# A change to a kernel

A Trainium2 kernel in raw Bass. Each change is traced through the code before it is run; then its result is given, and at the end why.

## The inputs

From the reference program:

~~~python
kernel_name = 'mk_seq_preln_d2_jaxref_r8_1d0784'
~~~

The reference program's inputs, by name, type and shape:

~~~text
L0_attn_x: float32 [2, 1024, 128]
L0_attn_Wq: float32 [128, 128]
L0_attn_Wk: float32 [128, 128]
L0_attn_Wv: float32 [128, 128]
L0_attn_Wo: float32 [128, 128]
L0_attn_W_gamma: float32 [16]
L0_attn_b_gamma: float32 [16]
L0_attn_W_lambda: float32 [16]
L0_attn_b_lambda: float32 [16]
L0_ffn_router_w: float32 [16, 128]
L0_ffn_bias: float32 [16]
L0_ffn_gate_w: float32 [16, 128, 128]
L0_ffn_up_w: float32 [16, 128, 128]
L0_ffn_down_w: float32 [16, 128, 128]
L0_ffn_sh_gate_w: float32 [128, 256]
L0_ffn_sh_up_w: float32 [128, 256]
L0_ffn_sh_down_w: float32 [256, 128]
L1_attn_A: float32 [128, 128]
L1_attn_B: float32 [128, 128]
L1_attn_C: float32 [128, 128]
L1_attn_gamma: float32 [128]
L1_attn_beta: float32 [128]
L1_ffn_q_w: float32 [128, 128]
L1_ffn_q_b: float32 [128]
L1_ffn_k_w: float32 [128, 64]
L1_ffn_k_b: float32 [64]
L1_ffn_v_w: float32 [128, 64]
L1_ffn_v_b: float32 [64]
L1_ffn_o_w: float32 [128, 128]
L1_ffn_o_b: float32 [128]
L1_ffn_router_w: float32 [128, 8]
L1_ffn_router_b: float32 [8]
L1_ffn_w1: float32 [8, 128, 256]
L1_ffn_b1: float32 [8, 256]
L1_ffn_w2: float32 [8, 256, 128]
L1_ffn_b2: float32 [8, 128]
~~~

## The kernel

This version passes the check below. Parts that the changes do not touch are left out, as marked.

~~~python
from contextlib import ExitStack
import concourse.bass as bass
from concourse import mybir
F32 = mybir.dt.float32
I32 = mybir.dt.int32
F16 = mybir.dt.float16
BF16 = mybir.dt.bfloat16
ALU = mybir.AluOpType
ACT = mybir.ActivationFunctionType
AX = mybir.AxisListType.X
B, T, D = 2, 1024, 128
P = 128
NT = B * T // P
TB = T // P
CH = 512
NC = B * T // CH
# ... lines 17 to 19 left out
H3, KPH = 16, 4
LAT = H3 * KPH
E1, TOPK = 8, 2
HG = 4
NHG = H3 // HG
# ... lines 25 to 28 left out
    def __init__(self, eng, sem, base=0):
        self.eng, self.sem, self.base, self.n = eng, sem, base, 0
# ... lines 31 to 40 left out
        link(nc.vector.scalar_tensor_tensor(out=t, in0=x, scalar=-0.5, in1=t, op0=ALU.mult, op1=ALU.mult))
        link(nc.vector.scalar_tensor_tensor(out=y, in0=t, scalar=1.5, in1=y, op0=ALU.add, op1=ALU.mult))
# ... lines 43 to 50 left out
    link(nc.vector.scalar_tensor_tensor(out=cv, in0=dif, scalar=0.25, in1=cv, op0=ALU.mult, op1=ALU.add))
    rsqrt(nc, link, rstd, cv, dif)
def layer_norm(nc, link, dst, src, stats, small, done, n=NT):
    for i in range(n):
        ins = nc.vector.bn_stats(stats[:, i, :], src[:, i, :])
# ... lines 56 to 60 left out
def build(nc, a, out, stage):
    ctx = ExitStack()
    with ctx:
        def sb(name, shape, dt=F32):
            return ctx.enter_context(nc.sbuf_tensor(name, shape, dt))
        def sem(name):
            return ctx.enter_context(nc.semaphore(name))
        banks = ctx.enter_context(nc.psum_tensor("banks", [P, 8, 512], F32))
        ps = [banks[:, i, :] for i in range(8)]
# ... lines 70 to 94 left out
def scoped(nc, own):
    def sb(name, shape, dt=F32):
        return own.enter_context(nc.sbuf_tensor(name, shape, dt))
    def sem(name):
        return own.enter_context(nc.semaphore(name))
    return sb, sem
def gated_recurrence(nc, own, a, m, g, ps):
    sb, sem = scoped(nc, own)
    x, xn, xT, stats, small, ident = (m[k] for k in ("x", "xn", "xT", "stats", "small", "ident"))
# ... lines 104 to 117 left out
    S = sb("S", [P, 2, T])
# ... lines 119 to 126 left out
    k_ps, w_done, S_done, qS_done, o_ps = (sem("a_" + n) for n in ("kps", "w", "S", "qS", "o"))
    def spread(gate):
        return gate.rearrange("p i (h o) -> p (i h) o", o=1).broadcast_to([P, NT * H1, DK])
    with nc.Block() as block:
        @block.sync
        def _(sp):
# ... lines 133 to 135 left out
            for k, name in enumerate(("W_gamma", "b_gamma", "W_lambda", "b_lambda")):
                src = a[name].rearrange("(o h) -> o h", o=1)
# ... lines 138 to 166 left out
        def _(pool):
            pool.wait_ge(ld_w, 48)
            for j in range(DK):
                src = wT[:, 1, j::DK].rearrange("p (h o) -> p h o", o=1).broadcast_to([P, H1, DK])
# ... lines 171 to 182 left out
        def _(pe):
# ... lines 184 to 200 left out
            for c in range(NC):
# ... lines 202 to 207 left out
                for k in range(2):
                    for i in range(4):
                        mm = nc.tensor.transpose(ps[2 * (c % 2) + k][:, P * i:P * i + P],
# ... lines 211 to 217 left out
            def key_column(n):
                if n >= 2:
                    pe.wait_ge(w_done, n - 1)
                for h in range(2):
                    c = T * (n // DK) + CH * h
                    mm = nc.tensor.matmul(ps[2 * (n % 2) + h][:], wk_rep[:, n % DK, :], xT[:, c:c + CH],
# ... lines 224 to 226 left out
            for n in range(B * DK):
# ... lines 228 to 231 left out
                for i in range(TB):
                    mm = nc.tensor.matmul(ps[4 + 2 * b + i // 4][:, P * (i % 4):P * (i % 4) + P],
# ... lines 234 to 237 left out
        def _(ve):
# ... lines 239 to 258 left out
            for k in range(2):
                link(nc.vector.tensor_tensor(gat[:, k], s1[:], bc(2 * k), ALU.mult))
                ins = nc.vector.tensor_tensor(gat[:, k], gat[:, k], bc(2 * k + 1), ALU.add)
# ... lines 262 to 278 left out
            for n in range(B * DK):
                b = n // DK
                ve.wait_ge(k_ps, n + 1)
                for h in range(2):
                    ins = nc.vector.tensor_tensor(w[:, n % 2, CH * h:CH * h + CH],
# ... lines 284 to 297 left out
def turn_tiles(nc, eng, ps, src, ident, ready, turned, first=0):
# ... lines 299 to 301 left out
def grouped_experts(nc, own, a, m, g, ps):
    sb, sem = scoped(nc, own)
    x, xn, xT, stats, small, ident = (m[k] for k in ("x", "xn", "xT", "stats", "small", "ident"))
    wt = sb("b_wt", [P, 2, 3, D])
    rw = sb("b_rw", [P, E0])
    bias = sb("b_bias", [P, E0])
# ... lines 308 to 318 left out
    ld_c, ld_w = sem("b_ld_c"), [sem("b_ld_w0"), sem("b_ld_w1")]
# ... lines 320 to 324 left out
    with nc.Block() as block:
        @block.sync
        def _(sp):
# ... lines 328 to 336 left out
            with nc.sync.Fori(1, W0 // 2) as f:
                for k in range(2):
                    sp.wait_ge(y_ps, f * (2 * NC) + (k - 1) * NC)
                    sp.dma_start(wt[:, k].rearrange("p m c -> p (m c)"),
                                 w[k, bass.ds(f, 1)].rearrange("o r c -> r (o c)")).then_inc(ld_w[k], 16)
        @block.scalar
        def _(act):
            for c in range(NC):
                act.wait_ge(xT_ps, 4 * c + 4)
                nc.scalar.copy(xT[:, CH * c:CH * c + CH], ps[c][:]).then_inc(xT_done, 1)
# ... lines 347 to 356 left out
        def _(pe):
            turn_tiles(nc, pe, ps, xn, ident, xn_done, xT_ps)
            pe.wait_ge(ld_c, 64)
            pe.wait_ge(xT_done, NC)
            for i in range(NT):
                mm = nc.tensor.matmul(ps[4][:, E0 * i:E0 * i + E0], xT[:, P * i:P * i + P], rw[:], start=True, stop=True)
            mm.then_inc(logit, 1)
# ... lines 364 to 370 left out
            def down(k, e, c):
                pe.wait_ge(hu_done, e * NC + (c + 3))
                pe.wait_ge(acc_done, e * NC + (c + 1))
                for i in range(4):
                    mm = nc.tensor.matmul(ps[4 + c % 2][:, P * i:P * i + P], act_[:, c, P * i:P * i + P],
                                          wt[:, k, 2, :], start=True, stop=True)
                mm.then_inc(y_ps, 1)
# ... lines 378 to 391 left out
        def _(ve):
# ... lines 393 to 428 left out
            def silu(e, c):
                ve.wait_ge(th_done, e * NC + (c + 1))
                nc.vector.scalar_tensor_tensor(out=act_[:, c, :], in0=th[:, c % 2, :], scalar=1.0, in1=ps[c % 2][:],
                                               op0=ALU.add, op1=ALU.mult).then_inc(gtmp, 1)
                ve.wait_ge(u_ps, e * NC + (c + 1))
                ve.wait_ge(gtmp, e * NC + (c + 1))
                nc.vector.tensor_tensor(act_[:, c, :], act_[:, c, :], ps[2 + c % 2][:], ALU.mult).then_inc(hu_done, 1)
            def accumulate(e, c):
                ve.wait_ge(y_ps, e * NC + (c + 1))
                for i in range(4 * c, 4 * c + 4):
                    ins = nc.vector.scalar_tensor_tensor(out=x[:, i, :], in0=ps[4 + c % 2][:, P * (i % 4):P * (i % 4) + P],
                                                         scalar=comb[:, i, bass.ds(e, 1)], in1=x[:, i, :],
                                                         op0=ALU.mult, op1=ALU.add)
                ins.then_inc(acc_done, 1)
# ... lines 443 to 462 left out
def gelu_recurrence(nc, own, a, m, g, ps):
    sb, sem = scoped(nc, own)
    x, xn, xT, stats, small, ident = (m[k] for k in ("x", "xn", "xT", "stats", "small", "ident"))
# ... lines 466 to 475 left out
    ld_w, dve, xn_done, xT_ps, xT_done = (sem("c_" + n) for n in ("ldw", "dve", "xn", "xT_ps", "xT"))
    zero, split, h1_done, hf_done, h2_done, z_ps, kept = (sem("c_" + n) for n in
                                                         ("zero", "split", "h1", "hf", "h2", "z", "kept"))
    y_ps, nrm, out_done = sem("c_y"), sem("c_nrm"), sem("c_out")
    xs = xT[:].rearrange("p (b t) -> p t b", b=B)
    with nc.Block() as block:
        @block.sync
        def _(sp):
            for k, name in enumerate(("AT", "BT", "CT")):
                sp.dma_start(wABC[:, k, :], a[name]).then_inc(ld_w, 16)
            for k, name in enumerate(("gamma", "beta")):
                sp.dma_start(gb[:, k, :], a[name].rearrange("(o e) -> o e", o=1).broadcast_to([P, D])).then_inc(ld_w, 16)
        @block.scalar
        def _(act):
            for c in range(NC):
                act.wait_ge(xT_ps, 4 * c + 4)
                nc.scalar.copy(xT[:, CH * c:CH * c + CH], ps[c][:]).then_inc(xT_done, 1)
            nc.scalar.preload_act_table(ACT.Gelu)
            with nc.scalar.Fori(0, T // RING) as r:
                for s in range(RING):
                    if s % HALF == 0:
                        act.wait_ge(kept, r * 2 + (s // HALF + 1))
                    z = ps[4 + 2 * (s // HALF) + s % 2][:, B * (s % HALF // 2):B * (s % HALF // 2) + B]
# ... lines 499 to 502 left out
        def _(pool):
            nc.gpsimd.memset(hall[:, 0, 0:2], 0.0).then_inc(kept, 2)
            with nc.gpsimd.Fori(0, T // RING) as r:
                for k in range(2):
                    pool.wait_ge(hf_done, r * RING + HALF * (k + 1))
                    nc.gpsimd.tensor_copy(hall[:, :, bass.ds(r * RING + k * HALF, HALF)],
                                          hf[:, HALF * k:HALF * k + HALF, :].rearrange("p t b -> p b t")).then_inc(kept, 1)
        @block.tensor
        def _(pe):
# ... lines 512 to 514 left out
            pe.wait_ge(split, 1)
            def inputs(k, par, t0):
                nc.tensor.matmul(ps[4 + 2 * k + par][:, 0:HALF], wABC[:, 1, :], xs[:, bass.ds(t0, HALF // 2, step=2), :],
                                 start=True, stop=True, skip_group_check=True)
            with nc.tensor.Fori(0, T // RING) as r:
                inputs(0, 0, r * RING)
                inputs(0, 1, r * RING + 1)
                for s in range(RING):
                    prev = (s - 1) % RING
                    z = ps[4 + 2 * (s // HALF) + s % 2][:, B * (s % HALF // 2):B * (s % HALF // 2) + B]
                    pe.wait_ge(h1_done, r * RING + (s + 1))
                    nc.tensor.matmul(z, A12[:, 1, :], h1[:, prev, :], start=False, stop=True, skip_group_check=True)
                    nc.tensor.matmul(z, A12[:, 0, :], h1[:, prev, :], start=False, stop=True, skip_group_check=True)
                    pe.wait_ge(h2_done, r * RING + (s + 1))
                    nc.tensor.matmul(z, A12[:, 0, :], h2[:, prev, :], start=False, stop=True,
                                     skip_group_check=True).then_inc(z_ps, 1)
                    if s in (4, 5):
                        inputs(1, s % 2, r * RING + (HALF + s % 2))
            for i in range(NT):
                if i == 0:
                    pe.wait_ge(kept, T // HALF + 2)
                hp = hall[:].rearrange("p b t -> p (b t)")[:, P * i:P * i + P]
                nc.tensor.matmul(ps[i // 4][:, P * (i % 4):P * (i % 4) + P], hp, wABC[:, 2, :],
                                 start=True, stop=True).then_inc(y_ps, 1)
        @block.vector
        def _(ve):
            link = Chain(ve, dve)
            nc.vector.memset(h1[:, RING - 1, :], 0.0).then_inc(h1_done, 1)
            nc.vector.memset(h2[:, RING - 1, :], 0.0).then_inc(h2_done, 1)
            nc.vector.memset(hf[:, RING - 1, :], 0.0).then_inc(zero, 2)
            layer_norm(nc, link, xn, x, stats, small, xn_done)
            ve.wait_ge(ld_w, 80)
            link(nc.vector.tensor_scalar(wABC[:, 0:2], wABC[:, 0:2], ZSCALE, None, ALU.mult))
            link(nc.vector.tensor_copy(A12[:, 0, :], wABC[:, 0, :]))
            link(nc.vector.tensor_copy(A1f[:], A12[:, 0, :]))
            nc.vector.tensor_tensor(A12[:, 1, :], wABC[:, 0, :], A1f[:], ALU.subtract).then_inc(split, 1)
            with nc.vector.Fori(0, T // RING) as r:
                for s in range(RING):
                    ve.wait_ge(hf_done, r * RING + (s + 1))
                    nc.vector.tensor_tensor(h2[:, s, :], hf[:, s, :], h1[:, s, :], ALU.subtract).then_inc(h2_done, 1)
            for i in range(NT):
                ve.wait_ge(y_ps, i + 1 if i % 4 else i + 4)
                ins = nc.vector.bn_stats(stats[:, i, :], ps[i // 4][:, P * (i % 4):P * (i % 4) + P])
            link(ins)
            ln_moments(nc, link, stats, small)
            for i in range(NT):
                ins = nc.vector.tensor_scalar(xn[:, i, :], ps[i // 4][:, P * (i % 4):P * (i % 4) + P],
                                              small[:, 0, i:i + 1], small[:, 1, i:i + 1], ALU.subtract, ALU.mult)
            link(ins)
            whole = lambda k: gb[:, k, :].rearrange("p (o e) -> p o e", o=1).broadcast_to([P, NT, D])
            link(nc.vector.tensor_tensor(xn[:], xn[:], whole(0), ALU.mult))
            link(nc.vector.tensor_tensor(xn[:], xn[:], whole(1), ALU.add))
            link(nc.vector.tensor_tensor(x[:], x[:], xn[:], ALU.add))
def attention_experts(nc, own, a, m, g, ps):
    sb, sem = scoped(nc, own)
    mla = sb("d_mla", [P, B * T])
    with ExitStack() as inner:
        attention(nc, inner, a, m, g, ps, mla)
    gelu_experts(nc, own, a, m, g, ps, mla)
PARTS = 3
# ... lines 575 to 582 stand in the diff
    for h in range(H3):
        for t, parts in enumerate(TERMS):
            for side in range(2):
                for k in range(KPH):
                    sel[side, h, k, h // HG, side, parts[side], h % HG, t * KPH + k] = 1
    return sel.reshape(P, NHG * 2 * PARTS * P)
def attention(nc, own, a, m, g, ps, mla):
    sb, sem = scoped(nc, own)
    x, xn, xT, stats, small, ident = (m[k] for k in ("x", "xn", "xT", "stats", "small", "ident"))
    banks = m["banks"]
    wqk = sb("d_wqk", [P, P])
    wv = sb("d_wv", [P, LAT])
    wo = sb("d_wo", [LAT, D])
    col = sb("d_col", [P, 3 + HG])
    vb = sb("d_vb", [P, LAT])
    sel = sb("d_sel", [P, NHG, 2, PARTS, P], BF16)
# ... lines 599 to 627 stand in the diff
            sp.dma_start(wqk[:], a["wqk"]).then_inc(ld_c, 16)
            sp.dma_start(wv[:], a["wv1"]).then_inc(ld_c, 16)
            sp.dma_start(wo[:], a["wo1"]).then_inc(ld_c, 16)
            sp.dma_start(col[:, 0:1], a["bqk"].rearrange("(p o) -> p o", o=1)).then_inc(ld_c, 16)
            sp.dma_start(col[:, 1:2], a["ob1"].rearrange("(p o) -> p o", o=1)).then_inc(ld_c, 16)
            sp.dma_start(col[:, 2:3 + HG], a["rows"]).then_inc(ld_c, 16)
            sp.dma_start(vb[:], a["vb1"].rearrange("(o e) -> o e", o=1).broadcast_to([P, LAT])).then_inc(ld_c, 16)
            sp.dma_start(sel[:].rearrange("p g s k c -> p (g s k c)"), a["sel"]).then_inc(ld_c, 16)
            sp.dma_start(idb[:], a["identb"]).then_inc(ld_c, 16)
        LOADS = 16 * 9
        @block.scalar
        def _(act):
            for c in range(NC):
                act.wait_ge(xT_ps, 4 * c + 4)
                nc.scalar.copy(xT[:, CH * c:CH * c + CH], ps[c][:]).then_inc(xT_done, 1)
            act.wait_ge(ld_c, LOADS)
            for c in range(NC):
# ... lines 645 to 682 stand in the diff
            for c in range(NC):
                act.wait_ge(mla_ps, c + 1)
                nc.scalar.activation(mla[:, CH * c:CH * c + CH], ps[4 + c][:], ACT.Identity, bias=col[:, 1:2]).then_inc(fin, 1)
        @block.gpsimd
        def _(pool):
            nc.gpsimd.memset(vs[:], 1.0).then_inc(vs_done, 1)
# ... lines 689 to 706 stand in the diff
            pe.wait_ge(ld_c, LOADS)
            for c in range(NC):
                pe.wait_ge(xT_done, c + 1)
                nc.tensor.matmul(ps[4 + c][:], wqk[:], xT[:, CH * c:CH * c + CH], start=True, stop=True).then_inc(qk_ps, 1)
# ... lines 711 to 813 stand in the diff
                pe.wait_ge(aoT_done, c + 1)
                nc.tensor.matmul(ps[4 + c][:], wo[:], aoT[:, CH * c:CH * c + CH], start=True, stop=True).then_inc(mla_ps, 1)
# ... lines 816 to 880 stand in the diff
    x, ident = m["x"], m["ident"]
    wt = sb("e_wt", [P, 2, 4, D])
    b1 = sb("e_b1", [P, 2 * E1])
    b1e = sb("e_b1e", [P, 2, 2])
    b2 = sb("e_b2", [E1, D])
    rw = sb("e_rw", [P, E1])
    rb = sb("e_rb", [P, E1])
    low = sb("e_low", [P, E1, E1])
    rank = sb("e_rank", [P, 2, NT, E1 * E1])
    rk = sb("e_rk", [P, NT, E1])
    pr = sb("e_pr", [P, NT, E1])
    tot = sb("e_tot", [P, NT])
    combT = sb("e_combT", [E1, B * T])
    act_ = sb("e_act", [P, 2, 2, CH])
    ld_c, ld_w = sem("e_ld_c"), [sem("e_ld_w0"), sem("e_ld_w1")]
    b_cur = sem("e_b_cur")
    dve, logit, arg, ex_done, comb_done = (sem("e_" + n) for n in ("dve", "logit", "arg", "ex", "comb"))
    cT_ps, cT_done, b_ps, h_ps, act_done, y_ps, acc_done = (sem("e_" + n) for n in
                                                           ("cT_ps", "cT", "b_ps", "h", "act", "y", "acc"))
    with nc.Block() as block:
        @block.sync
        def _(sp):
            w = a["moe1"].rearrange("(f k) r c -> k f r c", k=2)
            for k in range(2):
                sp.dma_start(wt[:, k].rearrange("p m c -> p (m c)"), w[k, 0]).then_inc(ld_w[k], 16)
            for dst, src in ((rw[:], a["router1"]), (b1[:], a["b1T"]), (b2[:], a["b2"]),
                             (rb[:], a["rb1"].rearrange("(o e) -> o e", o=1).broadcast_to([P, E1])),
                             (low[:].rearrange("p i j -> p (i j)"),
                              a["low_1"].rearrange("(o e) -> o e", o=1).broadcast_to([P, E1 * E1]))):
                sp.dma_start(dst, src).then_inc(ld_c, 16)
            with nc.sync.Fori(1, E1 // 2) as f:
                for k in range(2):
                    sp.wait_ge(y_ps, f * (2 * NC) + ((k - 1) * NC + 2))
                    sp.dma_start(wt[:, k].rearrange("p m c -> p (m c)"),
                                 w[k, bass.ds(f, 1)].rearrange("o r c -> r (o c)")).then_inc(ld_w[k], 16)
        @block.scalar
        def _(act):
# ... lines 918 to 920 left out
            for c in range(NC):
                act.wait_ge(cT_ps, 4 * c + 4)
                nc.scalar.copy(combT[:, CH * c:CH * c + CH], ps[4 + c % 2][0:E1, :]).then_inc(cT_done, 1)
            nc.scalar.preload_act_table(ACT.Gelu)
            with nc.scalar.Fori(0, E1 // 2) as f:
              for k in range(2):
                e = f * 2 + k
                nc.scalar.copy(b1e[:, k], b1[:, bass.ds(e * 2, 2)]).then_inc(b_cur, 1)
                act.wait_ge(b_cur, e + 1)
                for c in range(NC):
                    act.wait_ge(y_ps, e * NC + (c + 1))
                    for h in range(2):
                        act.wait_ge(h_ps, e * (2 * NC) + (2 * c + h + 1))
                        nc.scalar.activation(act_[:, c % 2, h, :], ps[2 * (c % 2) + h][:], ACT.Gelu,
                                             bias=b1e[:, k, h:h + 1]).then_inc(act_done, 1)
        @block.tensor
        def _(pe):
            pe.wait_ge(ld_c, 80)
            for i in range(NT):
                mm = nc.tensor.matmul(ps[6][:, E1 * i:E1 * i + E1], mla[:, P * i:P * i + P], rw[:], start=True, stop=True)
            mm.then_inc(logit, 1)
# ... lines 942 to 948 left out
            for i in range(NT):
                c = i // 4
                mm = nc.tensor.matmul(ps[c][:, P * (i % 4):P * (i % 4) + P], combT[:, P * i:P * i + P], b2[:],
                                      start=True, stop=True)
            mm.then_inc(b_ps, 1)
            pe.wait_ge(acc_done, 2)
            def up(k, e, c):
                if k or c >= 2:
                    pe.wait_ge(act_done, e * (2 * NC) + 2 * (c - 1))
                for h in range(2):
                    nc.tensor.matmul(ps[2 * (c % 2) + h][:], wt[:, k, h, :], mla[:, CH * c:CH * c + CH],
                                     start=True, stop=True).then_inc(h_ps, 1)
            def down(k, e, c):
                pe.wait_ge(act_done, e * (2 * NC) + (2 * c + 2))
                pe.wait_ge(acc_done, e * NC + (c + 1))
                for i in range(4):
                    for h in range(2):
                        mm = nc.tensor.matmul(ps[4 + c % 2][:, P * i:P * i + P], act_[:, c % 2, h, P * i:P * i + P],
                                              wt[:, k, 2 + h, :], start=(h == 0), stop=(h == 1))
                mm.then_inc(y_ps, 1)
            with nc.tensor.Fori(0, E1 // 2) as f:
# ... lines 970 to 981 left out
        def _(ve):
# ... lines 983 to 986 left out
            ve.wait_ge(ld_c, 80)
# ... lines 988 to 991 left out
            nc.vector.tensor_tensor(pr[:], pr[:], wide(tot[:], E1), ALU.subtract).then_inc(arg, 1)
# ... lines 993 to 1003 left out
            nc.vector.tensor_tensor(pr[:], pr[:], wide(tot[:], E1), ALU.mult).then_inc(comb_done, 1)
            ve.wait_ge(b_ps, 1)
            for c in range(NC):
                xs = x[:, 4 * c:4 * c + 4, :].rearrange("p i d -> p (i d)")
                ins = nc.vector.tensor_tensor(xs, xs, ps[c][:], ALU.add)
            ins.then_inc(acc_done, 2)
            ve.wait_ge(acc_done, 2)
            with nc.vector.Fori(0, E1) as e:
                for c in range(NC):
                    ve.wait_ge(y_ps, e * NC + (c + 3))
                    for i in range(4 * c, 4 * c + 4):
                        ins = nc.vector.scalar_tensor_tensor(out=x[:, i, :], in0=ps[4 + c % 2][:, P * (i % 4):P * (i % 4) + P],
                                                             scalar=pr[:, i, bass.ds(e, 1)], in1=x[:, i, :],
                                                             op0=ALU.mult, op1=ALU.add)
                    ins.then_inc(acc_done, 1)
_STAGE = 4
def kernel(**inputs):
# ... lines 1021 to 1025 left out
    arrays = {
# ... lines 1027 to 1037 left out
        "rows": np.stack([np.tile(np.isin(np.arange(32), MAX_ROW + np.arange(PARTS)), HG)]
# ... lines 1039 to 1058 left out
~~~

## The check

Each version is built for the chip and then run in the instruction-level simulator with its race detector on. The run must end, and the outputs must be finite and agree with the reference within bounds. A version can fail by a data race, a semaphore race, a deadlock, NaN or inf, wrong values, a read of memory that it has not written, or a refusal by the build. The simulator fills memory that was never written with NaN and refuses most reads of bytes that still belong to an earlier tile.

## Change 1, to the kernel above

~~~diff
--- before.py
+++ after.py
@@ -575,8 +575,13 @@
 TERMS = ((0, 0), (0, 1), (1, 0), (1, 1), (0, 2), (2, 0))
 MAX_ROW = len(TERMS) * KPH
 GROUPS = B * NHG
-K_AT, Q_AT = 1, 3
 UNITS = HG * TB
+AHEAD = 4
+PIECES = 4
+PIECE = T // PIECES
+TURN_AT = 6
+MAX_AT = UNITS - 2
+READ = 2 * PIECES
 def selections():
     import numpy as np
     sel = np.zeros((2, H3, KPH, NHG, 2, PARTS, HG, 32), np.float32)
@@ -599,29 +604,40 @@
     idb = sb("d_idb", [P, P], BF16)
     qk = sb("d_qk", [P, B * T])
     part = sb("d_part", [P, PARTS, B * T], BF16)
-    vall = sb("d_vall", [P, NT, H3, KPH])
+    vall = sb("d_vall", [P, GROUPS, TB, HG, KPH])
     vs = sb("d_vs", [P, 2, TB, HG, 32])
-    kall = sb("d_kall", [P, T], BF16)
+    rows = sb("d_rows", [P, 2, GROUPS, T], BF16)
     km = sb("d_km", [P, 2, HG, T], BF16)
-    qs = sb("d_qs", [P, T], BF16)
-    qm = sb("d_qm", [P, T], BF16)
+    qh = sb("d_qh", [P, 2, HG, T], BF16)
+    qm = sb("d_qm", [P, 2, T], BF16)
     mx = sb("d_mx", [P, 2, TB, HG])
-    mtop = sb("d_mtop", [P, 2, TB, HG])
+    mtop = sb("d_mtop", [P, TB, HG])
     mrow = sb("d_mrow", [P, TB, HG, 32], BF16)
     NE = 2 * HG
     ex = sb("d_ex", [P, NE, T])
     ot = sb("d_ot", [P, T])
     rs = sb("d_rs", [P, TB, HG])
     ao = sb("d_ao", [P, NT, LAT])
-    aoT = sb("d_aoT", [LAT, B * T])
+    aoT = xT[0:LAT]
     ld_c, dve, xn_done, xT_ps, xT_done = (sem("d_" + n) for n in ("ldc", "dve", "xn", "xT_ps", "xT"))
     qk_ps, qk_done, split, v_ps, v_done, hs_in = (sem("d_" + n) for n in ("qk_ps", "qk", "split", "v_ps", "v", "hs"))
-    k_ps, k_out, q_ps, q_out, km_done, vs_done = (sem("d_" + n) for n in ("k_ps", "k_out", "q_ps", "q_out", "km", "vs"))
+    r_ps, r_out, km_done, qh_done, vs_done = (sem("d_" + n) for n in ("r_ps", "r_out", "km", "qh", "vs"))
     s_ps, s_max, m_done, qm_ps, qm_out = (sem("d_" + n) for n in ("s_ps", "smax", "m", "qm_ps", "qm_out"))
     e_ps, e_done, pv, ot_done, ot_ps, ao_done = (sem("d_" + n) for n in ("e_ps", "e", "pv", "ot", "ot_ps", "ao"))
     aoT_ps, aoT_done, mla_ps, fin = (sem("d_" + n) for n in ("aoT_ps", "aoT", "mla_ps", "fin"))
     ready, mdve, rs_done = sem("d_ready"), sem("d_mdve"), sem("d_rs")
     aov = ao[:].rearrange("p (b s) (g c) -> p b g s c", b=B, g=NHG)
+    SPREADS = [(n, side, h) for n in range(GROUPS) for side in (1, 0) for h in range(2)]
+    def bank_of(i):
+        return ps[2 + i % 6]
+    def groups(engine, body):
+        body(0, 0, False, 2)
+        body(1, 1, True, 2)
+        with engine.Fori(1, GROUPS // 2 - 1) as f:
+            for k in range(2):
+                body(f * 2 + k, k, True, 2)
+        body(GROUPS - 2, 0, True, 1)
+        body(GROUPS - 1, 1, True, 0)
     with nc.Block() as block:
         @block.sync
         def _(sp):
@@ -645,38 +661,37 @@
                 act.wait_ge(qk_ps, c + 1)
                 nc.scalar.activation(qk[:, CH * c:CH * c + CH], ps[4 + c][:], ACT.Identity, bias=col[:, 0:1]).then_inc(qk_done, 1)
             nc.scalar.preload_act_table(ACT.Exp)
-            def k_rows(n):
+            for i, (n, side, h) in enumerate(SPREADS):
+                act.wait_ge(r_ps, i + 1)
+                dst = rows[:, side, n, CH * h:CH * h + CH]
+                if side:
+                    nc.scalar.activation(dst, bank_of(i)[:], ACT.Identity, bias=col[:, 2:3]).then_inc(r_out, 1)
+                else:
+                    nc.scalar.copy(dst, bank_of(i)[:]).then_inc(r_out, 1)
+            def q_rows(n, k):
                 for h in range(2):
-                    act.wait_ge(k_ps, n * 2 + (h + 1))
-                    nc.scalar.activation(kall[:, CH * h:CH * h + CH], ps[h][:], ACT.Identity,
-                                         bias=col[:, 2:3]).then_inc(k_out, 1)
-            def q_rows(n, dst, made, taken):
-                for h in range(2):
-                    act.wait_ge(made, n * 2 + (h + 1))
-                    nc.scalar.copy(dst[:, CH * h:CH * h + CH], ps[h][:]).then_inc(taken, 1)
-            def group(n, more):
+                    act.wait_ge(qm_ps, n * 2 + (h + 1))
+                    nc.scalar.copy(qm[:, k, CH * h:CH * h + CH], ps[h][:]).then_inc(qm_out, 1)
+            def take_outputs(n, h):
+                act.wait_ge(pv, n * (TB * PIECES) + (READ + (TB - 1) * PIECES + 2 * (h + 1)))
+                nc.scalar.copy(ot[:, CH * h:CH * h + CH], ps[6 + h][:]).then_inc(ot_done, 1)
+            def group(n, k, before, after):
                 for u in range(UNITS):
                     act.wait_ge(e_ps, n * UNITS + (u + 1))
                     if u % HG == 0:
-                        act.wait_ge(pv, n * TB + (u // HG + 1))
-                    nc.scalar.activation(ex[:, (u % NE), :], banks[:, 2 + 2 * (u % 2):4 + 2 * (u % 2), :].rearrange("p k c -> p (k c)"),
+                        act.wait_ge(pv, n * (TB * PIECES) + ((u // HG - 2) * PIECES + PIECES + READ))
+                    nc.scalar.activation(ex[:, u % NE, :], banks[:, 2 + 2 * (u % 2):4 + 2 * (u % 2), :].rearrange("p k c -> p (k c)"),
                                          ACT.Exp, scale=0.5).then_inc(e_done, 1)
-                    if more and u == K_AT + 1:
-                        k_rows(n + 1)
-                    if more and u == Q_AT + 1:
-                        q_rows(n + 1, qs, q_ps, q_out)
-                act.wait_ge(pv, n * TB + (TB + 2))
-                nc.scalar.copy(ot[:], banks[:, 6:8, :].rearrange("p k c -> p (k c)")).then_inc(ot_done, 1)
-                if more:
-                    q_rows(n + 1, qm, qm_ps, qm_out)
-            k_rows(0)
-            q_rows(0, qs, q_ps, q_out)
-            q_rows(0, qm, qm_ps, qm_out)
-            with nc.scalar.Fori(0, GROUPS // 2 - 1) as f:
-                for k in range(2):
-                    group(f * 2 + k, True)
-            group(GROUPS - 2, True)
-            group(GROUPS - 1, False)
+                    if before and u in (2, 3):
+                        if u == 2:
+                            act.wait_ge(ot_ps, n)
+                        take_outputs(n - 1, u - 2)
+                    if after and u == MAX_AT:
+                        q_rows(n + 1, 1 - k)
+            q_rows(0, 0)
+            groups(nc.scalar, group)
+            for h in range(2):
+                take_outputs(GROUPS - 1, h)
             for c in range(NC):
                 act.wait_ge(aoT_ps, 4 * c + 4)
                 nc.scalar.copy(aoT[:, CH * c:CH * c + CH], ps[c][0:LAT, :]).then_inc(aoT_done, 1)
@@ -689,18 +704,34 @@
             nc.gpsimd.memset(mrow[:].rearrange("p s h c -> p (s h c)"), 0.0).then_inc(ready, 1)
             pool.wait_ge(xn_done, NT)
             nc.gpsimd.tensor_tensor(x[:], x[:], xn[:], ALU.add).then_inc(hs_in, 1)
-            pool.wait_ge(v_done, NT // 4)
+            def one_head_rows(dst, side, n, done):
+                for hh in range(HG):
+                    src = rows[:, side, bass.ds(n, 1), :].rearrange("p o t -> p (o t)")
+                    nc.gpsimd.tensor_scalar(dst[:, hh, :], src, col[:, 3 + hh:4 + hh], None, ALU.mult).then_inc(done, 1)
+            def values_of(n, k):
+                src = vall[:, bass.ds(n, 1)].rearrange("p o s h k -> p (o s) h k")
+                nc.gpsimd.tensor_copy(vs[:, k, :, :, 0:KPH], src).then_inc(vs_done, 1)
+            pool.wait_ge(ld_c, LOADS)
+            pool.wait_ge(r_out, 4)
+            one_head_rows(km[:, 0], 1, 0, km_done)
+            pool.wait_ge(r_out, 8)
+            one_head_rows(qh[:, 1], 0, 1, qh_done)
+            pool.wait_ge(v_done, B)
             pool.wait_ge(vs_done, 1)
-            vv = vall[:].rearrange("p (b s) (g h) k -> p b g s (h k)", b=B, g=NHG)
-            with nc.gpsimd.Fori(0, B) as b:
-                with nc.gpsimd.Fori(0, NHG // 2) as hp:
-                    for k in range(2):
-                        n = b * NHG + hp * 2 + k
-                        pool.wait_ge(ot_done, n + 1)
-                        for h in range(HG):
-                            src = vv[:, bass.ds(b, 1), bass.ds(hp * 2 + k, 1), :, KPH * h:KPH * h + KPH]
-                            ins = nc.gpsimd.tensor_copy(vs[:, k, :, h, 0:KPH], src.rearrange("p a c s k -> p (a c s) k"))
-                        ins.then_inc(vs_done, 1)
+            values_of(0, 0)
+            def group(n, k, more):
+                if more:
+                    pool.wait_ge(s_ps, n * (2 * UNITS) + 2 * UNITS)
+                    one_head_rows(qh[:, k], 0, n + 2, qh_done)
+                pool.wait_ge(e_ps, n * UNITS + 1)
+                one_head_rows(km[:, 1 - k], 1, n + 1, km_done)
+                pool.wait_ge(pv, n * (TB * PIECES) + (READ + 1))
+                values_of(n + 1, 1 - k)
+            pool.wait_ge(r_out, len(SPREADS))
+            with nc.gpsimd.Fori(0, GROUPS // 2 - 1) as f:
+                for k in range(2):
+                    group(f * 2 + k, k, True)
+            group(GROUPS - 2, 0, False)
         @block.tensor
         def _(pe):
             turn_tiles(nc, pe, ps, xn, ident, xn_done, xT_ps)
@@ -711,103 +742,116 @@
             for i in range(NT):
                 nc.tensor.matmul(ps[i // 8][:, LAT * (i % 8):LAT * (i % 8) + LAT], xT[:, P * i:P * i + P], wv[:],
                                  start=True, stop=True).then_inc(v_ps, 1)
-            pe.wait_ge(v_done, NT // 4)
-            pe.wait_ge(split, 1)
-            pe.wait_ge(ready, 1)
-            def select(bank, hg, side, b, h, stop):
+            pe.wait_ge(qk_done, NC)
+            def spread(i):
+                n, side, h = SPREADS[i]
+                c = (n // NHG) * T + CH * h
+                if i >= 6:
+                    pe.wait_ge(r_out, i - 5)
                 for k in range(PARTS):
-                    mm = nc.tensor.matmul(bank[:], sel[:, bass.ds(hg, 1), side, k, :].rearrange("p o c -> p (o c)"),
-                                          part[:, k, bass.ds(b * T + CH * h, CH)],
-                                          start=(k == 0), stop=(k == PARTS - 1 and stop), skip_group_check=True)
-                return mm
-            def k_select(n):
-                if not isinstance(n, int) or n:
-                    pe.wait_ge(ao_done, n)
+                    if i < 4:
+                        pe.wait_ge(split, PARTS * (c // CH) + k + 1)
+                    mm = nc.tensor.matmul(bank_of(i)[:], sel[:, n % NHG, side, k, :], part[:, k, c:c + CH],
+                                          start=(k == 0), stop=(k == PARTS - 1))
+                mm.then_inc(r_ps, 1)
+            def scores(n, k, u):
                 for h in range(2):
-                    select(ps[h], n % NHG, 1, n // NHG, h, True).then_inc(k_ps, 1)
-            def q_select(n):
-                pe.wait_ge(k_out, n * 2 + 2)
+                    if not isinstance(n, int) or n or u:
+                        pe.wait_ge(s_max, n * (2 * UNITS) + (2 * u + h - 1))
+                    nc.tensor.matmul(ps[h][:], qh[:, k, u % HG, P * (u // HG):P * (u // HG) + P],
+                                     rows[:, 1, bass.ds(n, 1), CH * h:CH * h + CH].rearrange("p o t -> p (o t)"),
+                                     start=True, stop=True).then_inc(s_ps, 1)
+            def scores_after(n, k, u, after):
+                if u + AHEAD < UNITS:
+                    if after >= 1:
+                        scores(n + 1, 1 - k, u + AHEAD)
+                elif after >= 2:
+                    if u + AHEAD == UNITS:
+                        pe.wait_ge(qh_done, n * HG + 3 * HG)
+                    scores(n + 2, k, u + AHEAD - UNITS)
+            def q_and_max(n, seen):
+                pe.wait_ge(m_done, n + 1)
+                pe.wait_ge(s_max, seen)
                 for h in range(2):
-                    select(ps[h], n % NHG, 0, n // NHG, h, True).then_inc(q_ps, 1)
-            def scores(n, k, u):
-                st, hh = u // HG, u % HG
-                if u == 0:
-                    pe.wait_ge(q_out, n * 2 + 2)
-                if st == 0:
-                    pe.wait_ge(km_done, n * HG + (hh + 1))
-                for h in range(2):
-                    if 2 * u + h >= 2:
-                        pe.wait_ge(s_max, n * (2 * UNITS) + (2 * u + h - 1))
-                    nc.tensor.matmul(ps[h][:], qs[:, P * st:P * st + P], km[:, k, hh, CH * h:CH * h + CH],
-                                     start=True, stop=True).then_inc(s_ps, 1)
-            def q_and_max(n):
-                pe.wait_ge(m_done, n + 1)
-                for h in range(2):
-                    select(ps[h], n % NHG, 0, n // NHG, h, False)
+                    nc.tensor.matmul(ps[h][:], idb[:], rows[:, 0, bass.ds(n, 1), CH * h:CH * h + CH].rearrange("p o t -> p (o t)"),
+                                     start=True, stop=False, skip_group_check=True)
                     for i in range(4):
                         st = 4 * h + i
                         mm = nc.tensor.matmul(ps[h][:, P * i:P * i + P], mrow[:, st].rearrange("p h c -> p (h c)"), idb[:],
                                               start=False, stop=True, skip_group_check=True)
                     mm.then_inc(qm_ps, 1)
-                pe.wait_ge(qm_out, n * 2 + 2)
-            def exps(n, k, u):
+            def weights(n, k, u):
                 tt, hh = u // HG, u % HG
-                if u >= 2:
+                if not isinstance(n, int) or n or u >= 2:
                     pe.wait_ge(e_done, n * UNITS + (u - 1))
                 for h in range(2):
                     mm = nc.tensor.matmul(ps[2 + 2 * (u % 2) + h][:], km[:, k, hh, P * tt:P * tt + P],
-                                          qm[:, CH * h:CH * h + CH], start=True, stop=True)
+                                          qm[:, k, CH * h:CH * h + CH], start=True, stop=True)
                 mm.then_inc(e_ps, 1)
-            def values(n, k, tt):
-                pe.wait_ge(e_done, n * UNITS + HG * (tt + 1))
-                for h in range(2):
-                    for hh in range(HG):
-                        mm = nc.tensor.matmul(ps[6 + h][32 * hh:32 * hh + 32, :], vs[:, k, tt, hh, :],
-                                              ex[:, (HG * tt + hh) % NE, CH * h:CH * h + CH],
-                                              start=(tt == 0), stop=(tt == TB - 1),
-                                              tile_position=(0, 32 * hh), skip_group_check=True)
+            def values(n, k, v):
+                tt, piece = v // PIECES, v % PIECES
+                if piece == 0:
+                    pe.wait_ge(e_done, n * UNITS + HG * (tt + 1))
+                c = PIECE * piece
+                for hh in range(HG):
+                    mm = nc.tensor.matmul(ps[6 + c // CH][32 * hh:32 * hh + 32, c % CH:c % CH + PIECE], vs[:, k, tt, hh, :],
+                                          ex[:, (HG * tt + hh) % NE, c:c + PIECE],
+                                          start=(tt == 0), stop=(tt == TB - 1),
+                                          tile_position=(0, 32 * hh), skip_group_check=True)
                 mm.then_inc(pv, 1)
-            LAG = 2
-            def group(n, k, more):
-                pe.wait_ge(vs_done, n + 2)
-                if more:
-                    done = 0
-                for u in range(UNITS + LAG):
-                    if u < UNITS:
-                        exps(n, k, u)
-                    if u % HG == LAG - 1 and u > HG:
-                        if u // HG == 1:
-                            pe.wait_ge(ot_done, n + 2)
-                        values(n, k, u // HG - 1)
-                    if more:
-                        if u == K_AT:
-                            k_select(n + 1)
-                        if u == Q_AT:
-                            q_select(n + 1)
-                        if Q_AT < u:
-                            upto = min(UNITS, (u - Q_AT) * UNITS // (UNITS + LAG - 1 - Q_AT))
-                            while done < upto:
-                                scores(n + 1, 1 - k, done)
-                                done += 1
-                if more:
-                    q_and_max(n + 1)
-                else:
-                    pe.wait_ge(ao_done, n + 1)
-                pe.wait_ge(ot_done, n + 3)
+            def turn_outputs(n, seen):
+                pe.wait_ge(ot_done, n * 2 + 2)
+                pe.wait_ge(s_max, seen)
                 for i in range(TB):
                     mm = nc.tensor.transpose(ps[i // 4][:, P * (i % 4):P * (i % 4) + P], ot[:, P * i:P * i + P], ident[:])
                 mm.then_inc(ot_ps, 1)
-            k_select(0)
-            q_select(0)
+            def group(n, k, before, after):
+                seen = lambda u: n * (2 * UNITS) + (2 * UNITS + 2 * (u + AHEAD))
+                for u in range(UNITS):
+                    if u == 0:
+                        pe.wait_ge(qm_out, n * 2 + 2)
+                        pe.wait_ge(km_done, n * HG + HG)
+                    weights(n, k, u)
+                    if before and u < PIECES:
+                        values(n - 1, 1 - k, UNITS - PIECES + u)
+                    if u == PIECES:
+                        pe.wait_ge(vs_done, n + 2)
+                    if u >= PIECES:
+                        if before and u in (PIECES, PIECES + 2):
+                            pe.wait_ge(ot_done, n * 2 - 1 + (u - PIECES) // 2)
+                        values(n, k, u - PIECES)
+                    if before and u == TURN_AT:
+                        turn_outputs(n - 1, seen(u) if after else GROUPS * 2 * UNITS)
+                    if before and u == TURN_AT and after:
+                        pe.wait_ge(ao_done, n)
+                    if u == MAX_AT + 1 and after:
+                        pe.wait_ge(qm_out, n * 2 + 4)
+                    scores_after(n, k, u, after)
+                    if u == MAX_AT and after:
+                        q_and_max(n + 1, seen(u + 1) if after == 2 else GROUPS * 2 * UNITS)
+            for i in range(4):
+                spread(i)
+            pe.wait_ge(qh_done, HG)
+            done = 4
             for u in range(UNITS):
+                if u == 2:
+                    pe.wait_ge(v_done, B)
                 scores(0, 0, u)
-            q_and_max(0)
-            with nc.tensor.Fori(0, GROUPS // 2 - 1) as f:
-                for k in range(2):
-                    group(f * 2 + k, k, True)
-            group(GROUPS - 2, 0, True)
-            group(GROUPS - 1, 1, False)
-            pe.wait_ge(ao_done, B * NHG + 1)
+                while done < len(SPREADS) and done < 4 + (u + 1):
+                    spread(done)
+                    done += 1
+            pe.wait_ge(qh_done, 2 * HG)
+            pe.wait_ge(ready, 1)
+            for u in range(AHEAD):
+                scores(1, 1, u)
+            q_and_max(0, 2 * (UNITS + AHEAD))
+            pe.wait_ge(r_out, len(SPREADS))
+            groups(nc.tensor, group)
+            for v in range(UNITS - PIECES, UNITS):
+                values(GROUPS - 1, 1, v)
+            pe.wait_ge(ao_done, GROUPS - 1)
+            turn_outputs(GROUPS - 1, GROUPS * 2 * UNITS)
+            pe.wait_ge(ao_done, GROUPS)
             for i in range(NT):
                 nc.tensor.transpose(ps[i // 4][0:LAT, P * (i % 4):P * (i % 4) + P], ao[:, i, :], ident[:]).then_inc(aoT_ps, 1)
             for c in range(NC):
@@ -816,65 +860,73 @@
         @block.vector
         def _(ve):
             link = Chain(ve, dve)
-            nc.vector.memset(rs[:], 0.0).then_inc(pv, 2)
-            nc.vector.memset(ot[:, 0:2], 0.0).then_inc(ot_done, 2)
-            nc.vector.memset(ao[:, 0, 0:2], 0.0).then_inc(ao_done, 1)
+            nc.vector.memset(rs[:], 0.0).then_inc(pv, READ)
             layer_norm(nc, link, xn, x, stats, small, xn_done)
-            ve.wait_ge(qk_done, NC)
-            for k in range(PARTS):
-                link(nc.vector.tensor_copy(part[:, k, :], qk[:]))
-                if k < PARTS - 1:
-                    link(nc.vector.tensor_tensor(qk[:], qk[:], part[:, k, :], ALU.subtract))
-            nc.vector.memset(mx[:], 0.0).then_inc(split, 1)
-            ve.wait_ge(ld_c, LOADS)
-            for c in range(NT // 4):
+            for c in range(NC):
+                ve.wait_ge(qk_done, c + 1)
+                at = slice(CH * c, CH * c + CH)
+                for k in range(PARTS):
+                    nc.vector.tensor_copy(part[:, k, at], qk[:, at]).then_inc(split, 1)
+                    if k < PARTS - 1:
+                        ve.wait_ge(split, PARTS * c + k + 1)
+                        link(nc.vector.tensor_tensor(qk[:, at], qk[:, at], part[:, k, at], ALU.subtract))
+                if c == 1:
+                    ve.wait_ge(ld_c, LOADS)
+                    ve.wait_ge(r_out, 4)
+                    for hh in range(HG):
+                        nc.vector.tensor_scalar(qh[:, 0, hh, :], rows[:, 0, 0, :], col[:, 3 + hh:4 + hh], None,
+                                                ALU.mult).then_inc(qh_done, 1)
+            for b in range(B):
                 ve.wait_ge(v_ps, NT)
-                nc.vector.tensor_tensor(vall[:, 4 * c:4 * c + 4].rearrange("p i h k -> p i (h k)"),
-                                        ps[c // 2][:, LAT * 4 * (c % 2):LAT * 4 * (c % 2) + LAT * 4].rearrange("p (i e) -> p i e", i=4),
-                                        vb[:].rearrange("p (o e) -> p o e", o=1).broadcast_to([P, 4, LAT]),
+                nc.vector.tensor_tensor(vall[:, NHG * b:NHG * b + NHG].rearrange("p g s h k -> p s g (h k)"),
+                                        ps[b][:].rearrange("p (s g e) -> p s g e", s=TB, g=NHG),
+                                        vb[:].rearrange("p (o g e) -> p o g e", o=1, g=NHG).broadcast_to([P, TB, NHG, HG * KPH]),
                                         ALU.add).then_inc(v_done, 1)
             NM = 6
-            def maxima(n, k):
-                ve.wait_ge(k_out, n * 2 + 2)
-                for hh in range(HG):
-                    nc.vector.tensor_scalar(km[:, k, hh, :], kall[:], col[:, 3 + hh:4 + hh], None, ALU.mult).then_inc(km_done, 1)
-                for u in range(UNITS):
-                    for h in range(2):
-                        ve.wait_ge(s_ps, n * (2 * UNITS) + (2 * u + h + 1))
-                        nc.vector.tensor_reduce(mx[:, h, u // HG, u % HG:u % HG + 1], ps[h][:], AX, ALU.max).then_inc(s_max, 1)
-                ve.wait_ge(s_max, (n + 1) * (2 * UNITS))
+            def maximum(n, u):
+                for h in range(2):
+                    ve.wait_ge(s_ps, n * (2 * UNITS) + (2 * u + h + 1))
+                    nc.vector.tensor_reduce(mx[:, h, u // HG, u % HG:u % HG + 1], ps[h][:], AX, ALU.max).then_inc(s_max, 1)
+            def maxima_to_rows(n, after):
+                ve.wait_ge(s_max, n * (2 * UNITS) + 2 * UNITS)
                 mlink = Chain(ve, mdve, n * NM)
-                mlink(nc.vector.tensor_tensor(mtop[:, 0], mx[:, 0], mx[:, 1], ALU.max))
-                mlink(nc.vector.tensor_scalar(mtop[:, 0], mtop[:, 0], -1.0, None, ALU.mult))
+                mlink(nc.vector.tensor_tensor(mtop[:], mx[:, 0], mx[:, 1], ALU.max))
+                mlink(nc.vector.tensor_scalar(mtop[:], mtop[:], -1.0, None, ALU.mult))
                 for p in range(PARTS):
                     at = mrow[:, :, :, MAX_ROW + p]
                     if p < PARTS - 1:
-                        mlink(nc.vector.tensor_copy(at, mtop[:, 0]))
-                        mlink(nc.vector.tensor_tensor(mtop[:, 0], mtop[:, 0], at, ALU.subtract))
+                        mlink(nc.vector.tensor_copy(at, mtop[:]))
+                        mlink(nc.vector.tensor_tensor(mtop[:], mtop[:], at, ALU.subtract))
                     else:
-                        nc.vector.tensor_copy(at, mtop[:, 0]).then_inc(m_done, 1)
+                        nc.vector.tensor_copy(at, mtop[:]).then_inc(m_done, 1)
                 assert mlink.n == NM
             def outputs(n):
                 ve.wait_ge(ot_ps, n + 1)
-                for h in range(2):
-                    o = ps[h][:].rearrange("p (s q c) -> p s q c", s=4, q=HG)
-                    ins = nc.vector.reciprocal(rs[:, 4 * h:4 * h + 4, :], o[:, :, :, KPH])
-                ins.then_inc(rs_done, 1)
+                o = banks[:, 0:2, :].rearrange("p b (s q c) -> p (b s) q c", s=4, q=HG)
+                nc.vector.reciprocal(rs[:], o[:, :, :, KPH]).then_inc(rs_done, 1)
                 ve.wait_ge(rs_done, n + 1)
-                for h in range(2):
-                    o = ps[h][:].rearrange("p (s q c) -> p s q c", s=4, q=HG)
-                    for q in range(HG):
-                        dst = aov[:, bass.ds(n // NHG, 1), bass.ds(n % NHG, 1), 4 * h:4 * h + 4, KPH * q:KPH * q + KPH]
-                        ins = nc.vector.tensor_tensor(dst.rearrange("p a c s k -> p (a c s) k"), o[:, :, q, 0:KPH],
-                                                      rs[:, 4 * h:4 * h + 4, q:q + 1].broadcast_to([P, 4, KPH]), ALU.mult)
-                ins.then_inc(ao_done, 1)
-            maxima(0, 0)
-            with nc.vector.Fori(0, GROUPS // 2 - 1) as f:
-                for k in range(2):
-                    maxima(f * 2 + (k + 1), 1 - k)
-                    outputs(f * 2 + k)
-            maxima(GROUPS - 1, 1)
-            outputs(GROUPS - 2)
+                dst = aov[:, bass.ds(n // NHG, 1), bass.ds(n % NHG, 1), :, :]
+                nc.vector.tensor_tensor(dst.rearrange("p a c s (q k) -> p (a c s) q k", q=HG), o[:, :, :, 0:KPH],
+                                        rs[:].rearrange("p s (q o) -> p s q o", o=1).broadcast_to([P, TB, HG, KPH]),
+                                        ALU.mult).then_inc(ao_done, 1)
+            def group(n, k, before, after):
+                for u in range(UNITS):
+                    if before and u == TURN_AT:
+                        outputs(n - 1)
+                    if u + AHEAD < UNITS:
+                        if after >= 1:
+                            maximum(n + 1, u + AHEAD)
+                    elif after >= 2:
+                        maximum(n + 2, u + AHEAD - UNITS)
+                    if u + AHEAD == UNITS - 1 and after:
+                        maxima_to_rows(n + 1, after)
+            ve.wait_ge(ready, 1)
+            for u in range(UNITS):
+                maximum(0, u)
+            maxima_to_rows(0, 1)
+            for u in range(AHEAD):
+                maximum(1, u)
+            groups(nc.vector, group)
             outputs(GROUPS - 1)
 def gelu_experts(nc, own, a, m, g, ps, mla):
     sb, sem = scoped(nc, own)
~~~

### Trace

1. Hunks in order.
   - Constants: K_AT and Q_AT go. AHEAD=4, PIECES=4, PIECE=256, TURN_AT=6, MAX_AT=30 and READ=8 arrive. UNITS=32, GROUPS=8, TB=8, HG=4, NHG=4.
   - Buffers: vall is regrouped, rows `[P,2,8,T]` bf16 is new, qh `[P,2,4,T]` and qm `[P,2,T]` are new shapes, and aoT becomes `xT[0:LAT]`.
   - Semaphores: r_ps, r_out and qh_done replace the k and q ones.
   - ACT: rows evacuation, q_rows, and take_outputs split into halves.
   - Pool: km, qh and vs production.
   - PE: spreads, scores two groups ahead, values in pieces.
   - DVE: split per chunk, maxima, outputs.

2. Space per partition. Added: rows 2·8·1024·2 = 32768 and qh 16384. qm goes 2048→4096 (+2048). Removed: kall 2048, qs 2048, one mtop half 128, aoT 8192. Net growth is about 38.8 KB. The named attention tiles: sel 4·2·3·128·2 = 6144, idb 256, qk 8192, part 12288, vall 4096, vs 2·8·4·32·4 = 8192, rows 32768, km 16384, qh 16384, qm 4096, mx 256, mrow 2048, ex 32768, ot 4096, ao 4096, small ones about 1.5K. Sum is near 153.5K. Outside it: mla 8192, x 8192, xn 8192, xT 8192, and other small buffers, about 34K. The total is about 187K against roughly 208K usable, so it fits unless the unseen allocation is large.

3. SPREADS order is n, side 1 then 0, h 0 and 1, so 32 entries. `bank_of(i)` = ps[2 + i%6]. Spread 0–3 go to banks 2–5. Earlier users: ps[4..7] held qk, and ps[0..3] the xT turns. `pe.wait_ge(qk_done, NC)` closes banks 4–7, and xT_done NC closes 2 and 3. The v matmuls use ps[0] and ps[1] (NT=16, i//8), each bank 8·64 = 512 columns, and DVE reads them until v_done B=2.

4. Spread waits. For i<4 the part wait is `PARTS*(c//CH)+k+1`. n=0, h=0 gives c=0, waits 1, 2, 3; h=1 gives 4, 5, 6. On i=2 the waits are already met. Split increments: the DVE copies are ordered, and each next copy k+1 follows link(subtract), which itself waited on split. Copy 0 of chunk c+1 follows copy 2 of chunk c with no wait on split between. Can completions on one semaphore from one in-order queue be a semaphore race? Both increments come from the same DVE queue, which is strict FIFO, and the data touched is disjoint. Same-engine order suffices.
   For batch 1, spreads 16 and up read part chunks 2 and 3. Is split ≥12 waited for? No split wait exists for i≥4. The PE wait before them is v_done B in u==2. On DVE, v_done comes after the whole chunk loop, and the last copy's completion precedes the v_done increment by in-order completion. Spreads: done starts 4, u=0 issues i=4, u=1 issues i=5, and u=2 waits v_done first. Spreads 4 and 5 have n=1, batch 0, chunks 0 and 1, covered by split 6.

5. Does scores(0,0,0) need other waits? `pe.wait_ge(qh_done, HG)`: DVE writes qh[:,0] at c==1 after r_out 4. rows side 1 of n=0 is r_out 1–2, and DVE observed r_out 4 before qh_done, so the order is transitive. Bank ps[0] at u=0: `scores` skips the s_max wait for n=0, u=0 only (`n or u`), for both h. The matmul into ps[0] and ps[1] for u=0 follows the v matmuls, which DVE reads until v_done. PE's v_done wait comes only at u==2. So does scores u=0 overwrite ps[0] before DVE reads the values? u=1 waits s_max ≥ 2·1+0−1 = 1.

6. Follow it on DVE. DVE order: chunk loop c=0, c=1 (ends with four qh_done increments), c=2, c=3, then b=0 `ve.wait_ge(v_ps, NT)` and the read of ps[0], then ps[1]. PE after qh_done ≥4 issues `scores(0, 0, 0)`: a start=True matmul into ps[0], columns 0–511. DVE is at that time in chunk 2 of the split and has not read ps[0]. Is there any intervening wait in `scores`? The code is `if not isinstance(n, int) or n or u:` with n=0, u=0: false. So PE writes ps[0] and ps[1] with nothing ordering the write after the DVE read of v in vall. Spread waits between: none touch v_done.

7. Check whether the v matmul banks differ. The v matmul line: `nc.tensor.matmul(ps[i // 8][:, LAT * (i % 8):...` targets ps[0] and ps[1], in context and unchanged. DVE reads `ps[b][:].rearrange("p (s g e) -> ...")`, ps[0] and ps[1]. The score bank is `ps[h][:]`, the same. The removed line `pe.wait_ge(v_done, NT // 4)` stood before everything there. Its replacement sits at `if u == 2:`, after u=0 and u=1.

8. Could u=1 matter as well? It waits s_max ≥ 1, which DVE gives only in `maximum(0, 0)`, after both v_done. So u=1 blocks until then, and the wait at u==2 adds nothing for u=0. The conclusion of step 6 stands provided that no line between qh_done and scores holds PE. The printed sequence is `for i in range(4): spread(i)`, `pe.wait_ge(qh_done, HG)`, `done = 4`, then the loop.

9. Is the order guaranteed some other way, such as qh_done ordering after the v read? DVE's qh_done increments come inside the `c == 1` branch, before `for b in range(B)`. No other engine adds to qh_done before Pool's group 1: Pool waits r_out 8, and spreads 4–7 come after scores(0,0,0). Hence nothing covers it. The Trainium skill warns that same-bank accesses by two engines must be semaphore-guarded, and the race detector sees an unordered DVE read and PE write. Even without overlap in time, vall would receive scores, which would be wrong values.

10. Other places. Pool's qh_done and DVE's: Pool's increments 5–8 need r_out 8, which needs spreads 4–7, issued after PE's qh_done ≥4, so the thresholds are not met by mixed sources. ACT e-waits: u=0, n=0 gives pv ≥ (0−2)·4+4+8 = 4, met by READ=8 from the memset. For ex reuse, u=8 waits pv ≥ 12, that is four pieces of tt=0, issued at PE u=4..7, with no cycle since weights(8) needs only e_done 7.
    Outputs: `before` at u=4 waits ot_done 2n−1, and ACT take_outputs at its u=2 and 3 needs pv of group n−1, complete at PE u=3. pv ≥ 32n−32+8+28+2 = 32n+6 counts half 0, and +2 half 1; the last pieces of tt=7 are pieces 0–1, then 2–3. These agree.
    turn_outputs writes banks 0 and 1 after s_max seen(6) = 64n+64+20, and DVE reaches `outputs` at u=6 after maxima through u=9 of group n+1, which is 2·10 = 20. These agree.
    aoT over xT: its last read is the v matmuls, long before. `bank_of` for spreads 26–31 against weights banks is closed by `pe.wait_ge(r_out, len(SPREADS))`.

11. Forecast. The first fault expected is the unordered pair in ps[0] and ps[1]: DVE's value reads with v_done against PE's scores(0,0,0), whose only waits end at qh_done ≥4, signalled before those reads. It sits in straight-line setup code, and no schedule closes it by a semaphore. The detector should report a data race ahead of any comparison of values.

Verdict before the run: it fails with a data race (chance of passing: 5 in 100).

### Result

The version failed with a data race.

~~~text
PsumBankConflict: PSUM bank conflict (core 0): DVE READ(banks) and the earlier PE WRITE(banks) both use PSUM bank 0, partitions 0-31, and nothing orders them: the earlier instruction is PE instruction #3913 and engine DVE is only synchronized with PE instructions through #3912.
Prior Instruction I-3604 :  PE Matmult wait:S[d_qh]>=4 out=[dt.float32@banks_set:[[4096, 128], [1, 512]]] in=[dt.bfloat16@d_rows_set+8192:[[16384, 128], [1, 512]], dt.bfloat16@d_qh_set:[[8192, 128], [1, 128]]] start_tensor_calc=True stop_tensor_calc=True tile_size=(128, 128) tile_position=(0, 0)  update:S[d_s_ps]++1
Current Instruction I-6701 : DVE TensorTensor wait:S[d_v_ps]>=16 out=[dt.float32@d_vall_set:[[1024, 128], [16, 8], [128, 4], [1, 16]]] in=[dt.float32@banks_set:[[4096, 128], [1, 512]], dt.float32@d_vb_set:[[64, 128], [0, 8], [1, 64]]] op=AluOpType.add  update:S[d_v]++1
~~~

## Trying a fix

Steps 5 to 9 found the reported conflict: PE #3913, the `d_qh` >= 4 matmul, meets DVE's `d_v_ps` read in bank 0; `if u == 2:` put the `v_done` wait too late. Step 10 missed a second fault: ACT waits `ot_ps` for n before `take_outputs(n - 1, ...)`, although `turn_outputs(n - 1)` needs those copies; n - 1 is due.

~~~diff
--- before.py
+++ after.py
@@ -685,5 +685,5 @@
                     if before and u in (2, 3):
                         if u == 2:
-                            act.wait_ge(ot_ps, n)
+                            act.wait_ge(ot_ps, n - 1)
                         take_outputs(n - 1, u - 2)
                     if after and u == MAX_AT:
@@ -835,5 +835,5 @@
             done = 4
             for u in range(UNITS):
-                if u == 2:
+                if u == 0:
                     pe.wait_ge(v_done, B)
                 scores(0, 0, u)
~~~

Both value reads now precede the first score write. The earlier wait cannot block: DVE needs only `v_ps` 16, the splits and `r_out` 4, all from work already issued. With n - 1, ACT in group 1 waits for 0, and in group 2 for the one turn already made, so the cycle through `ot_done` is gone. The chief risk is another late count in the long pipeline; the bank, `pv` and `s_max` counts otherwise agree. Chance of passing: 86 in 100.

The patched version gave wrong values.

~~~text
output 0 (2, 1024, 128): relative error 4.875e-02 (under 2e-2 is asked for); farthest at (0, 562, 15): -2.7211289405822754 for 3.4185287952423096
~~~

### A second try, on top of the first

The run shows that the bank conflict is gone and no deadlock remains; a fault that they hid now gives wrong values. In PE's `values`, a bank holds two pieces of 256 columns, and both set `start=(tt == 0)`. By the Trainium skill's PSUM page, `first_mm` clears the written bits of the whole bank in the written quadrants. Piece 1 thus clears piece 0's bits, and at tt=1 piece 0 overwrites its tt=0 sum instead of adding. Piece 3 does the same to piece 2. Columns 0-255 and 512-767 lose the first 128 keys from numerator and denominator; token 562 lies there. The repair must start only pieces 0 and 2, whose columns begin at `c % CH == 0`; the other two find clear bits and overwrite. The other printed split banks of the change finish each region before the next start.

~~~diff
--- before.py
+++ after.py
@@ -797,5 +797,5 @@
                     mm = nc.tensor.matmul(ps[6 + c // CH][32 * hh:32 * hh + 32, c % CH:c % CH + PIECE], vs[:, k, tt, hh, :],
                                           ex[:, (HG * tt + hh) % NE, c:c + PIECE],
-                                          start=(tt == 0), stop=(tt == TB - 1),
+                                          start=(tt == 0 and c % CH == 0), stop=(tt == TB - 1),
                                           tile_position=(0, 32 * hh), skip_group_check=True)
                 mm.then_inc(pv, 1)
~~~

Piece 0 visits all four quadrants before piece 1 begins, and piece 2 does so before piece 3, so each unstarted piece writes over clear bits at tt=0 and every piece adds from tt=1 on. No wait or count moves and no space is added. `skip_group_check=True` already covers the interleaved groups. The farthest error lay in an affected column, which fits; a second numerical slip elsewhere is the remaining risk. Chance of passing: 93 in 100.

The patched version passed the check.

The run confirms that both `start` and wait repairs together pass; it was not run on a chip. The patch cures the fault. It gives up overlap of `scores(0, 0, 0)` with DVE's later splits; reading the values before `qh_done` on DVE is another place. The `ot_ps` edit was never tested alone. Try 1's "DVE needs only `v_ps` 16, the splits and `r_out` 4" is false: DVE also waits `qk_done` and `ld_c`, both already reached.

## Why change 1 failed

The rule for the race is the one on the Trainium skill's PSUM page: two engines on one bank and quadrant must be ordered. The old kernel was protected by `pe.wait_ge(v_done, NT // 4)`, placed before any selection or score matmul.

A second rule decides the wrong values: a starting matmul clears written bits over the whole bank in the quadrants it writes, so a group still open there must not be followed by another start. Before the change, one 512-column matmul per head filled the bank's width, and `start=(tt == 0)` was right.

A chip would be harmed by both. An overlap raises `PSUM_COLLISION` and spoils reads, and an earlier PE write replaces the values with scores; the cleared bits give wrong sums with no error.

The trace in hindsight. Steps 5 to 9 decided the first result and hold: they had the pair, the banks and the missing wait.

Step 10 compared the counts of the later pipeline but raised neither of two further faults. It checked ACT's `pv` waits for `take_outputs` and not the `ot_ps` wait before them, which closes a cycle with `turn_outputs` from n = 1; no run showed that deadlock, since it was mended together with the race. It also passed over the second start in a shared bank, which the run of the first try bore out as wrong values and the patched version removed. Step 2's total leaned on left-out allocations.

To carry over. When a wait that guards PSUM banks is moved into a loop, check the trips before it, above all the first, whose own guard is skipped, against every access of another engine to those banks that is still outstanding. When a matmul is cut into pieces that share a bank, check which piece may still start it.
